# A change to a kernel

A Trainium2 kernel in Tile. Each change is traced through the code before it is run; then its result is given, and at the end why.

## The inputs

From the reference program:

~~~python
kernel_name = 'mk_adj_resnorm_d2_adj_64_8d294f'
def setup_inputs(seed: int = 0):
    np.random.seed(seed)
    _w = jnp.asarray
    def _rec_inputs():
        import jax
        import jax.numpy as jnp
        _gk = jax.random.key(seed)
        x = -0.006082 + 1.001 * jax.random.normal(jax.random.fold_in(_gk, 1), (128, 128, 64), jnp.float32)
        _a = jax.random.bernoulli(jax.random.fold_in(_gk, 2), 0.03125, (128, 128, 128))
        _a = jnp.logical_or(_a, jnp.swapaxes(_a, -1, -2))
        _a = jnp.logical_or(_a, jnp.eye(128, dtype=bool))
        _af = _a.astype(jnp.float32)
        _af = _af * jax.random.uniform(jax.random.fold_in(_gk, 3), (128, 128, 128), jnp.float32, 0.05, 4.42607)
        adj = _af
        return x, adj
    x, adj = _rec_inputs()
    def _L0_gnn_setup():
        import jax, jax.numpy as jnp
        import numpy as np
        key = jax.random.key(seed)
        ks = jax.random.split(key, 6)
        B, N, F, H, O = (2, 512, 64, 192, 64)
        x = jax.random.normal(ks[0], (B, N, F), dtype=jnp.float32)
        adj = jax.random.normal(ks[1], (B, N, N), dtype=jnp.float32)
        W1 = jax.random.normal(ks[2], (2 * F, H), dtype=jnp.float32) * (1.0 / np.sqrt(2 * F))
        b1 = jax.random.normal(ks[3], (H,), dtype=jnp.float32) * 0.02
        W2 = jax.random.normal(ks[4], (H, O), dtype=jnp.float32) * (1.0 / np.sqrt(H))
        b2 = jax.random.normal(ks[5], (O,), dtype=jnp.float32) * 0.02
        return {'x': x, 'adj': adj, 'W1': W1, 'b1': b1, 'W2': W2, 'b2': b2}
    _L0_gnn_all = _L0_gnn_setup()
    _L0_gnn_in = {k: v for k, v in _L0_gnn_all.items() if k in ('W1', 'b1', 'W2', 'b2', )}
    del _L0_gnn_all
    def _L1_gnn_setup():
        import jax, jax.numpy as jnp
        import numpy as np
        key = jax.random.key(seed)
        ks = jax.random.split(key, 8)
        B, N, D, H, O = (4, 4096, 64, 128, 64)
        feat = jax.random.normal(ks[0], (B, N, D), dtype=jnp.float32)
        adj = jax.random.uniform(ks[1], (B, N, N), dtype=jnp.float32)
        def lin(k, fan_in, fan_out):
            k1, k2 = jax.random.split(k)
            bound = 1.0 / np.sqrt(fan_in)
            W = jax.random.uniform(k1, (fan_in, fan_out), minval=-bound, maxval=bound, dtype=jnp.float32)
            b = jax.random.uniform(k2, (fan_out,), minval=-bound, maxval=bound, dtype=jnp.float32)
            return (W, b)
        W1, b1 = lin(ks[2], D, H)
        W2, b2 = lin(ks[3], H, H)
        W3, b3 = lin(ks[4], H, O)
        return {'feat': feat, 'adj': adj, 'W1': W1, 'b1': b1, 'W2': W2, 'b2': b2, 'W3': W3, 'b3': b3}
    _L1_gnn_all = _L1_gnn_setup()
    _L1_gnn_in = {k: v for k, v in _L1_gnn_all.items() if k in ('W1', 'b1', 'W2', 'b2', 'W3', 'b3', )}
    del _L1_gnn_all
    return {
        "x": x,
        "adj": adj,
        "L0_gnn_W1": _L0_gnn_in["W1"],
        "L0_gnn_b1": _L0_gnn_in["b1"],
        "L0_gnn_W2": _L0_gnn_in["W2"],
        "L0_gnn_b2": _L0_gnn_in["b2"],
        "L1_gnn_W1": _L1_gnn_in["W1"],
        "L1_gnn_b1": _L1_gnn_in["b1"],
        "L1_gnn_W2": _L1_gnn_in["W2"],
        "L1_gnn_b2": _L1_gnn_in["b2"],
        "L1_gnn_W3": _L1_gnn_in["W3"],
        "L1_gnn_b3": _L1_gnn_in["b3"],
    }
~~~

## The kernel

This version passes the check below. Parts that the changes do not touch are left out, as marked.

~~~python
from contextlib import ExitStack
import concourse.bass as bass
import concourse.tile as tile
from concourse import mybir
from concourse.masks import make_identity
from concourse._compat import with_exitstack
F32 = mybir.dt.float32
BF16 = mybir.dt.bfloat16
I32 = mybir.dt.int32
AF = mybir.ActivationFunctionType
OP = mybir.AluOpType
AX = mybir.AxisListType
# ... lines 13 to 17 left out
def gnn_kernel(ctx: ExitStack, tc: tile.TileContext, x, adj, w1, b1, w2, b2,
               v1, c1, v2, c2, v3, c3, out):
    nc = tc.nc
    B, N, F = x.shape
    H = w1.shape[1]
    O = w2.shape[1]
    H1 = v1.shape[1]
    P = 128
    HB = H // 3
    assert N == P and 2 * F == P and 2 * HB == P and H == 3 * HB and H1 == P and O == F and B % 4 == 0
    NP = B // 2
    LAY, E = [], 0
# ... lines 30 to 37 left out
    def const(shape, dt, name):
        return cpool.tile(shape, dt, name=name)
    degs = const([P, B], F32, "degs")
    with ExitStack() as fast:
        loads = fast.enter_context(tc.tile_pool(name="loads", bufs=8))
        prep = fast.enter_context(tc.tile_pool(name="prep", bufs=5))
        work = fast.enter_context(tc.tile_pool(name="work", bufs=5))
        ps_e = fast.enter_context(tc.tile_pool(name="ps_e", bufs=1, space=bass.MemoryType.PSUM))
        ps_m = fast.enter_context(tc.tile_pool(name="ps_m", bufs=1, space=bass.MemoryType.PSUM))
# ... lines 47 to 49 left out
class Flow:
# ... lines 51 to 60 left out
        self.mode = ""
# ... lines 62 to 76 left out
    def give(self, bank, event):
        self.free.append((event[0], bank))
    def _ready(self, step):
        engine, cost, after, banks, fn = step
        t = 0.0
        for ev in after:
# ... lines 83 to 95 left out
    def _switch(self, engine, mode):
        return self.CHANGE.get((self.mode, self._kind(mode)), 0.0) if engine == "PE" else 0.0
    def _rank(self, th):
        return th[0], th[1]
    def run(self):
        while self.threads:
# ... lines 102 to 105 left out
            else:
                t, th = min(ready, key=lambda r: (r[0], *self._rank(r[1])))
                first = th[4][0].split()[0].partition(":")[0]
                near = t + (self.NEAR_PE if first == "PE" else self.NEAR)
# ... lines 110 to 114 left out
            if banks:
                if not self.under_way:
                    self.free.sort(key=lambda f: f[0])
                args = [self.free.pop(0)[1] for _ in range(banks)]
            for e in engine.split():
                e, _, mode = e.partition(":")
                self.clock[e] = t + cost
                if e == "PE":
                    self.mode = self._kind(mode)
            fn(*args)
            self._next(th, ([t + cost + self.LAG], *args))
def sparse(tc, env):
    g = type("env", (), dict(env))
    nc, P, N, F, H, O, HB, H1, NP, E = (
# ... lines 129 to 137 stand in the diff
    AHEAD = 4
    DUE = {
        "prepare": (-43.06, -42.93, -39.21, -39.08, -35.87),
        "sort_x": (-26.76, -10.46, -10.33, -3.14, -3.02, 2.5, 2.63, 2.76, 2.89),
        "sort_mask": (-26.12, -25.99, -25.86, -23.42, -23.29, -23.16, -13.67, -13.28, -13.03,
                      -12.77, -2.63, -2.25, -1.99, -1.73),
        "turn": (-36.9, -36.77),
        "project_c": (-32.15, -29.32, -29.2, -29.07, -28.94, -4.17, -4.04),
        "finish": (12.64, 19.44, 19.57, 21.62, 21.75, 21.88, 22.01, 28.04, 28.17, 29.2, 33.56,
                   33.69, 33.82, 34.71, 43.31, 43.44, 44.47, 44.6, 46.52, 46.65, 48.06, 48.19,
                   59.87),
        "unit": [(-1.48, 0.96, 1.09), (2.12, 2.25, 2.37), (3.02, 3.14, 3.27), (3.66, 3.79, 3.91),
                 (4.68, 4.81, 4.94), (5.07, 5.2, 5.33), (5.97, 6.1, 6.22), (6.35, 6.48, 6.61),
                 (7.25, 11.61, 11.74)],
# ... lines 152 to 155 left out
    def begin_thread(name, p, gen):
        flow.start(ROUND * p, DUE[name], gen)
    def event(*key):
        return EV.setdefault(key, [])
    def happened(ev, *key):
        event(*key)[:] = ev
# ... lines 162 to 169 left out
    HALVES = (slice(0, P // 2), slice(P // 2, P))
    def tiled(out, lhsT, rhs, **kw):
        for h in HALVES:
            nc.tensor.matmul(out[h], lhsT[:, h], rhs, **kw)
    def upper(t):
        return t.bitcast(BF16).rearrange("p (n two) -> p n two", two=2)[:, :, 1]
    def flat(t):
        return t.rearrange("p s n -> p (s n)")
    const, temp = g.const, g.const
    SP = [0.7]
    def queued(cost):
        SP[0] = max(SP[0], max(flow.clock.values(), default=0.0)) + cost
        return [SP[0] + 2.6]
    def fetch(t, src):
        nc.sync.dma_start(t, src)
    ident = const([P, P], F32, "ident")
    identb = const([P, P], BF16, "identb")
    onesb = const([P, 2 * P], BF16, "onesb")
    mhalf = const([P, 2], F32, "mhalf")
    mone = const([P, 1], F32, "mone")
    small = const([P, P], BF16, "small")
    mtwo = const([P, HB], BF16, "mtwo")
    iotb = const([P, P], BF16, "iotb")
    iotf = const([P, P], F32, "iotf")
    prefix = const([P, P], BF16, "prefix")
    tie = const([P, P], BF16, "tie")
    jcol = const([P, 2], F32, "jcol")
    slotc = const([P, E], BF16, "slotc")
    srow = const([P, 3, P], F32, "srow")
    srow2 = const([P, P], BF16, "srow2")
    w1s = temp([P, 2, H], F32, "w1s")
    w2s = temp([P, 3, O], F32, "w2s")
# ... lines 202 to 209 stand in the diff
    v3s = const([P, O], F32, "v3s")
    b2r = const([P, O], F32, "b2r")
    b2p = const([P, O], BF16, "b2p")
    NR = 2 * O
    rows = temp([P, NR], F32, "rows")
    rowp = const([P, NR], BF16, "rowp")
    c3p = rowp
    cc = const([P, 6], F32, "cc")
    mean = temp([P, 2], F32, "mean")
    scratch = [temp([P, NR], BF16, "hi"), flat(work.tile([P, 3, N], F32, name="hm", bufs=4)), temp([P, NR], BF16, "mid"),
               temp([P, NR], BF16, "low")]
    first = const([P, NB], F32, "first")
    hit = const([P, NB], F32, "hit")
    bad = const([P, 1], BF16, "bad")
# ... lines 224 to 230 stand in the diff
    def op(engine, cost, fn, name, *after):
        ev, = yield (engine, cost, made(*after), 0, fn)
        happened(ev, "const", name)
    def halves(queue, t, src, ap):
        for s in range(2):
            queue.dma_start(t[s * F:(s + 1) * F],
                            bass.AP(tensor=src.tensor, offset=src.offset, ap=ap))
    def arrive():
        def fetch_w():
            halves(nc.scalar, w1s, g.w1, [[H, F], [F * H, 2], [1, H]])
            halves(nc.scalar, w2s, g.w2, [[O, HB], [HB * O, 3], [1, O]])
            nc.scalar.activation(mean[:, 0:1], mone, AF.Exp)
        yield from op("ACT", 4.1, fetch_w, "w2")
# ... lines 244 to 249 stand in the diff
        happened(queued(0.5), "const", "b2")
    def arrive_late():
        fetch(v2s, g.v2)
        fetch(v3s, g.v3)
        for s in range(2):
            fetch(v1d[s * F:(s + 1) * F], g.v1)
        for k, c in enumerate((g.c1, g.c2)):
            fetch(cc[:, 2 + k:3 + k], c.rearrange("(h one) -> h one", one=1))
        fetch(rows.rearrange("p (t n) -> p t n", t=2),
              bass.AP(tensor=g.c3.tensor, offset=g.c3.offset, ap=[[0, P], [0, 2], [1, O]]))
        happened(queued(2.2), "const", "v")
        happened([queued(1.6)[0] + 3.0], "const", "c")
    def parts(row, to, n):
        hi, rest, mid, low = (t[:, :n] for t in scratch)
        return [("hi", lambda e: e.tensor_copy(hi, row)),
                ("rest", lambda e: e.tensor_sub(rest, row, hi)),
                ("mid", lambda e: e.tensor_copy(mid, rest)),
                ("low", lambda e: e.tensor_sub(low, rest, mid))] + [
                    (f"{i}", lambda e, i=i, t=t: e.tensor_copy(to[32 * i:32 * i + 1, :],
                                                               t[32 * i:32 * i + 1, :]))
                    for i, t in enumerate((hi, mid, low))]
    def consts_pool():
# ... lines 272 to 283 left out
        flow.start(0.1, [0.0], consts_prefix(below))
        flow.start(DUE["sort_x"][0], [0.0], consts_slots())
    def consts_slots():
        v = nc.gpsimd
        iota = dict(allow_small_or_imprecise_dtypes=True)
        for i, (base, n, p0, p1, s) in enumerate(LAY):
# ... lines 290 to 296 left out
        yield from op("POOL", 0.2, lambda: v.memset(b2p, 0.0), "b2p0")
        for s in range(2):
            yield from op("POOL", 0.3, lambda: v.memset(v1p[:, s], 0.0), f"v1p0{s}")
    def consts_prefix(below):
        v = nc.vector
        below, pre0 = below[:, :N], below[:, N:]
        yield from op("DVE", 0.2, lambda: v.tensor_scalar(pre0, below, 0.0, None, op0=OP.is_ge),
                      "pre0", "below")
        yield from op("DVE", 0.2, lambda: v.scalar_tensor_tensor(
            prefix, below, 0.0, pre0, op0=OP.is_gt, op1=OP.add), "prefix", "pre0")
    def consts_dve():
        v = nc.vector
        yield from op("DVE", 0.2, lambda: v.memset(small, 1.0 / P), "small")
        yield from op("DVE", 0.3, lambda: v.memset(onesb, 1.0), "onesb")
        yield from op("DVE", 0.2, lambda: v.tensor_copy(identb, ident), "identb", "ident")
        yield from op("DVE", 0.15, lambda: v.tensor_scalar(jcol, jcol, 1.0 / P, None, op0=OP.mult),
# ... lines 313 to 319 stand in the diff
        yield from op("DVE", 0.1, lambda: v.memset(mtwo, -2.0), "mtwo")
        def scale():
            for p0, p1, s in BLOCKS:
# ... lines 323 to 329 stand in the diff
        yield from op("DVE", 0.25, lambda: v.tensor_scalar(wc[:, 0:H], w1s[:, 1], -1.0, None,
                                                           op0=OP.mult), "wc0", "w1")
        def transpose(t):
            for c in range(3):
                nc.tensor.transpose(t[:HB, c * P:(c + 1) * P], wc[:, c * HB:(c + 1) * HB], ident)
        ev, t = yield ("PE", 0.9, made("wc0", "ident"), 1, transpose)
        ev, = yield ("DVE", 0.5, [ev], 0, lambda: v.tensor_copy(
            wt.rearrange("h c k -> h (c k)"), t[:HB, :3 * P]))
        flow.give(t, ev)
        def product(t):
            for c in range(3):
                nc.tensor.matmul(t[:, :O], wt[:, c, :], w2s[:HB, c, :],
                                 start=(c == 0), stop=(c == 2))
        ev, t = yield ("PE", 1.0, [ev] + made("w2"), 1, product)
        ev, = yield ("DVE", 0.2, [ev], 0, lambda: v.tensor_scalar(wc[:, H:H + O], t[:, :O], 0.5,
                                                                  None, op0=OP.mult))
# ... lines 346 to 358 stand in the diff
            yield from op("POOL", 0.25, lambda: fn(nc.gpsimd), "b2" + name, *last)
            last = ["b2" + name]
        happened(event("const", "b22"), "const", "b2p")
    def consts_banks():
        def fill():
            for t in edges:
                for k in range(2):
                    nc.tensor.matmul(t[:, 2 * k * P:2 * (k + 1) * P], identb, onesb,
                                     start=(k == 0), stop=(k == 1))
        yield from op("PE", 1.7, fill, "banks", "identb", "onesb")
    def consts_late():
        v = nc.vector
# ... lines 371 to 377 stand in the diff
                nc.scalar.copy(v1p[s * F:(s + 1) * F, s, :], v1d[s * F:(s + 1) * F])
        yield from op("ACT", 0.6, v1diag, "v1p", "v", "v1p01")
        onesf = temp([P, P], F32, "onesf")
        yield from op("DVE", 0.2, lambda: v.memset(onesf, 1.0), "onesf")
        def sums(t):
            nc.tensor.matmul(t[:, O:O + 1], v2s, onesf[:, 0:1], start=True, stop=True)
            nc.tensor.matmul(t[:, :O], onesf, v3s, start=True, stop=True)
        ev, t = yield ("PE", 0.6, made("onesf", "v", "c"), 1, sums)
        c3 = rows[:, :O]
        ev, = yield ("DVE", 0.2, [ev], 0, lambda: v.tensor_sub(cc[:, 3:4], cc[:, 3:4], t[:, O:O + 1]))
        ev, = yield ("DVE", 0.2, [ev], 0, lambda: v.tensor_scalar(cc[:, 0:2], cc[:, 2:4], -1.0, None, op0=OP.mult))
        ev, = yield ("DVE", 0.2, [ev], 0, lambda: v.tensor_copy(cc[:, 4:6], cc[:, 2:4]))
        ev, = yield ("DVE", 0.2, [ev], 0, lambda: v.tensor_scalar(cc[:, 2:4], cc[:, 2:4], 1.0, None, op0=OP.add))
        happened(ev, "const", "cc")
        ev, = yield ("DVE", 0.2, [ev], 0, lambda: v.tensor_sub(c3, c3, t[:, :O]))
        flow.give(t, ev)
        for k, w in enumerate((v3s, c3)):
            m = mean[:, k:k + 1]
            for fn in (lambda: v.tensor_reduce(m, w, AX.X, OP.add),
                       lambda: v.tensor_scalar(m, m, 1.0 / O, None, op0=OP.mult),
                       lambda: v.tensor_scalar(w, w, m, None, op0=OP.subtract)):
                ev, = yield ("DVE", 0.2, [ev], 0, fn)
        ev, = yield ("DVE", 0.2, [ev], 0, lambda: v.tensor_copy(rows[:, O:], c3))
        happened(ev, "const", "v3s")
        happened(ev, "const", "rows")
        last = ["rows", "rowp0", "b2p"]
# ... lines 404 to 406 left out
        happened(event("const", "row2"), "const", "rowp")
    def load(p):
        ADJ[p] = loads.tile([P, 2, N], F32, name="adj")
        nc.sync.dma_start(ADJ[p], g.adj[2 * p:2 * p + 2].rearrange("b j k -> j b k"))
        XX[p] = loads.tile([P, 2, F], F32, name="xx", bufs=14)
        nc.sync.dma_start(XX[p], g.x[2 * p:2 * p + 2].rearrange("b j f -> j b f"))
    def prepare(p):
# ... lines 414 to 421 left out
        ev, = yield ("DVE", 0.54, [event("load", p)], 0, count)
# ... lines 423 to 427 left out
        ev, = yield ("POOL PORT", 0.32, [ev] + made("jcol"), 0, keys)
        def spread(key):
            for s in range(2):
                tiled(key[:, s * N:(s + 1) * N], degb[:, s:s + 1].to_broadcast([P, P]),
                      identb, start=True, stop=True)
        ev, key = yield ("PE:t", 0.12, [ev] + made("identb"), 1, spread)
# ... lines 434 to 440 left out
        ev, = yield ("DVE", 0.54, [ev] + made("tie"), 0, rank)
        flow.give(key, ev)
# ... lines 443 to 445 left out
                nc.vector.tensor_scalar(perm[:, s, :], iotf, pos[:, s:s + 1], None, op0=OP.is_equal)
        ev, = yield ("DVE PORT", 0.3, [ev] + made("iotf"), 0, permute)
        begin_thread("sort_x", p, sort_x(p, ev))
        begin_thread("sort_mask", p, sort_mask(p, ev))
    def sort_x(p, ev):
        d, xx, perm = S[p], XX[p], S[p]["perm"]
        def sort(xps):
            for s in range(2):
                nc.tensor.matmul(xps[s * F:(s + 1) * F, :N], xx[:, s, :], perm[:, s, :],
                                 start=True, stop=True)
        ev, xps = yield ("PE:t", 0.28, [ev], 1, sort)
        xsT = prep.tile([P, N], F32, name="xsT")
        ev, = yield ("ACT", act(N), [ev], 0, lambda: nc.scalar.copy(xsT, xps[:, :N]))
        flow.give(xps, ev)
# ... lines 460 to 495 stand in the diff
        ev, = yield ("POOL PORT", 1.05, [ev, evs], 0, lambda: nc.gpsimd.tensor_sub(corr, ea, sa))
        happened(ev, "corr", p)
    def sort_mask(p, ev):
        d, a, perm = S[p], ADJ[p], S[p]["perm"]
        def sort(t):
            for s in range(2):
                tiled(t[:, s * N:(s + 1) * N], d["mk"][:, s, :], upper(perm[:, s, :]),
                      start=True, stop=True)
            for s in range(2):
                tiled(t[:, (2 + s) * N:(3 + s) * N], upper(perm[:, s, :]), identb,
                      start=True, stop=True)
        ev, t = yield ("PE:t", 0.22, [ev], 1, sort)
        mtp = d["mtp"] = prep.tile([P, 2, N], BF16, name="mtp", bufs=7)
        permT = d["permT"] = prep.tile([P, 2, N], F32, name="permT", bufs=7)
        evm, = yield ("ACT", act(2 * N), [ev], 0, lambda: nc.scalar.copy(flat(mtp), t[:, :2 * N]))
        happened(evm, "mtp", p)
        ev, = yield ("ACT", act(2 * N), [ev], 0, lambda: nc.scalar.copy(flat(permT), t[:, 2 * N:]))
        flow.give(t, ev)
        happened(ev, "permT", p)
        ev, vps = yield ("PE:t", 0.12, [evm] + made("prefix"), 1,
                         lambda vps: tiled(vps[:, :2 * N], prefix, flat(mtp),
                                           start=True, stop=True))
        vp = prep.tile([P, 2, N], BF16, name="vp")
        ev, = yield ("ACT", act(2 * N), [ev], 0, lambda: nc.scalar.copy(flat(vp), vps[:, :2 * N]))
        flow.give(vps, ev)
        oh = d["oh"] = prep.tile([P, 2 * E], BF16, name="oh", bufs=5)
        for i, (base, n, p0, p1, sl) in enumerate(LAY):
            w = p1 - p0
            c = slice(base, base + n)
            ev, = yield ("DVE PORT", 0.08 + n / 960, [ev] + made("slotc"), 0,
                         lambda: nc.vector.tensor_tensor(
                             oh[:, 2 * base:2 * (base + n)].rearrange("p (b s w) -> p b s w", b=2, w=w),
                             vp[:, :, p0:p1].rearrange("p b (o w) -> p b o w", o=1)
                             .to_broadcast([P, 2, sl, w]),
                             slotc[:, c].rearrange("p (b s w) -> p b s w", b=1, w=w)
                             .to_broadcast([P, 2, sl, w]),
                             op=OP.is_equal))
            happened(ev, "oh", p, i)
    def turn(p):
        d, a, xx = S[p], ADJ[p], XX[p]
        def transpose(t):
            for s in range(2):
                nc.tensor.transpose(t[:, s * N:(s + 1) * N], a[:, s, :], ident)
            nc.tensor.transpose(t[:, 2 * N:3 * N], flat(xx), ident)
        ev, t = yield ("PE:x", 0.33, [event("load", p)] + made("ident"), 1, transpose)
        turned = d["turned"] = prep.tile([P, 3, N], F32, name="turned", bufs=9)
        ev, = yield ("ACT", act(3 * N), [ev], 0,
                     lambda: nc.scalar.copy(flat(turned), t[:, :3 * N]))
        flow.give(t, ev)
        happened(ev, "turned", p)
        begin_thread("project_c", p, project_c(p, ev))
    def project_c(p, ev):
        d = S[p]
        cols = H + O
        def project(*cps):
            for s in range(2):
                k = slice(s * F, (s + 1) * F)
# ... lines 553 to 561 stand in the diff
        d["cp"] = lambda i, s, c: low[:, s, c] if i == 2 else upper((cf, rest)[i][:, s, :])[:, c]
        hi = []
        for s in range(2):
            e, = yield ("ACT", act(cols), [ev], 0,
                        lambda: nc.scalar.copy(cf[:, s, :], cps[s][:, :cols]))
            hi.append(e)
        for s in range(2):
            ev, = yield ("DVE", dve(cols), [hi[s]], 0,
                         lambda: nc.vector.tensor_sub(rest[:, s, :], cps[s][:, :cols],
                                                      upper(cf[:, s, :])))
            flow.give(cps[s], ev)
        ev, = yield ("POOL PORT", 1.12, [ev], 0,
                     lambda: nc.gpsimd.tensor_sub(flat(low), flat(rest), upper(flat(rest))))
        happened(ev, "cp", p)
    LATE = NP - 1
    def norm(p, yps, ev, name, rest, shift):
        y = work.tile([P, 2, O], F32, name="y", bufs=6)
        ev, = yield ("DVE", dve(2 * O), [ev], 0,
                     lambda: nc.vector.tensor_add(flat(y), yps[:, :2 * O], flat(rest)))
        flow.give(yps, ev)
        st = work.tile([P, 2, 3], F32, name="st", bufs=12)
        ev, = yield ("DVE", 0.2, [ev], 0,
                     lambda: nc.vector.bn_stats(st.rearrange("p s t -> p (s t)"),
                                                y.rearrange("p s f -> p f s")))
        ve = work.tile([P, 2], F32, name="ve", bufs=12)
        rs = work.tile([P, 2], F32, name="rs", bufs=12)
        o = work.tile([P, 2, F], F32, name=name, bufs=6)
        def variance(v):
            v.tensor_scalar(ve, st[:, :, 2], 1.0 / F, EPS, op0=OP.mult, op1=OP.add)
        def power():
            nc.gpsimd.tensor_tensor(rs, ve, mhalf, op=OP.pow)
        def both(t):
            return t.rearrange("p (s o) -> p s o", o=1).to_broadcast([P, 2, F])
        def scale():
            t = y
            if shift:
                nc.gpsimd.tensor_sub(o, y, st[:, :, 1:2].to_broadcast([P, 2, F]))
                t = o
            nc.gpsimd.tensor_tensor(o, t, both(rs), op=OP.mult)
        def apply(v, s):
            if shift:
                v.tensor_scalar(o[:, s, :], y[:, s, :], st[:, s, 1:2], rs[:, s:s + 1],
                                op0=OP.subtract, op1=OP.mult)
            else:
                v.tensor_scalar(o[:, s, :], y[:, s, :], rs[:, s:s + 1], None, op0=OP.mult)
        if p < LATE:
            ev, = yield ("POOL", 1.1, [ev] + made("mhalf"), 0,
# ... lines 609 to 611 left out
        ev, = yield ("DVE", 0.1, [ev], 0, lambda: variance(nc.vector))
        ev, = yield ("POOL", 0.7, [ev] + made("mhalf"), 0, power)
        if shift:
            ev, = yield ("DVE", 0.4, [ev], 0, lambda: [apply(nc.vector, s) for s in range(2)])
        else:
            have = ev
            ev, = yield ("ACT", 0.3, [have], 0,
                         lambda: nc.scalar.activation(o[:, 0, :], y[:, 0, :], AF.Identity,
                                                      bias=0.0, scale=rs[:, 0:1]))
            evv, = yield ("DVE", 0.2, [have], 0, lambda: apply(nc.vector, 1))
            ev = [max(ev[0], evv[0])] + ev[1:] + evv[1:]
        return o, ev
    def elu(p, zb, ev, name, k):
        z = zb[:, :2 * N]
        c = cc[:, k:k + 1]
        zev = ev
        r = work.tile([P, 2 * N], F32, name="r", bufs=3)
        ev, = yield ("ACT", act(2 * N, 1), [ev] + made("cc"), 0,
                     lambda: nc.scalar.activation(r, z, AF.Relu, bias=c, scale=-1.0))
        e = work.tile([P, 2 * N], F32, name="e", bufs=5)
        ev, = yield ("ACT", act(2 * N), [ev], 0,
                     lambda: nc.scalar.activation(e, r, AF.Exp, scale=-1.0))
        h = work.tile([P, 2 * N], F32, name=name)
        if p < LATE:
            up = work.tile([P, 2 * N], F32, name="up", bufs=3)
            evr, = yield ("ACT", act(2 * N, 1), [zev] + made("cc"), 0,
                          lambda: nc.scalar.activation(up, z, AF.Relu, bias=cc[:, 4 + k:5 + k]))
            flow.give(zb, evr)
            ev, = yield ("POOL PORT", 0.64, [ev, evr], 0, lambda: nc.gpsimd.tensor_add(h, up, e))
            return h, ev
        ev, = yield ("DVE", dve(2 * N), [ev], 0,
                     lambda: nc.vector.scalar_tensor_tensor(h, z, cc[:, 2 + k:3 + k], e, op0=OP.add,
                                                            op1=OP.max))
        flow.give(zb, ev)
        return h, ev
    def overflow():
        v, B = nc.vector, 2 * NP
        over = slotc[:, :NB * B].rearrange("p (n b) -> p n b", n=NB)
        def before():
            for i, (p0, p1, sl) in enumerate(BLOCKS):
                v.memset(first[:, i:i + 1], float(p0))
        ev, = yield ("DVE", 0.5, [[0.0]], 0, before)
# ... lines 654 to 658 left out
        def rows_over(t):
            for i in range(NB):
                nc.tensor.matmul(t[:B, i:i + 1], over[:, i, :], onesb[:, 0:1], start=True, stop=True)
        ev, t = yield ("PE", 0.6, [ev], 1, rows_over)
        ev, = yield ("DVE", 0.1, [ev], 0, lambda: v.tensor_tensor(hit[:B], t[:B, :NB], first[:B],
                                                                  op=OP.is_gt))
        flow.give(t, ev)
        ev, = yield ("DVE", 0.1, [ev], 0, lambda: v.tensor_reduce(bad[:B], hit[:B], AX.X, OP.max))
        ev, t = yield ("PE", 0.1, [ev], 1, lambda t: nc.tensor.matmul(
            t[:1, :B], bad[:B], identb[:B, :B], start=True, stop=True))
        ev, = yield ("DVE", 0.2, [ev], 0, lambda: v.tensor_reduce(
            count, t[:1, :B].rearrange("o (n s) -> o n s", s=2), AX.X, OP.max))
        ev, = yield ("DVE", 0.2, [ev], 0, lambda: v.tensor_reduce(some, t[:1, :B], AX.X, OP.max))
        flow.give(t, ev)
    def finish(p):
        d, xx = S[p], XX[p]
        hm = work.tile([P, 3, N], F32, name="hm", bufs=4)
        late = p >= LATE
        ev, = yield ("DVE PORT" if late else "POOL PORT", 0.47 if late else 1.05,
                     [event("corr", p)] + [event("sums", p, i) for i in range(NB)], 0,
# ... lines 679 to 691 stand in the diff
        if p == NP - 1:
            due = DUE["finish"]
            flow.start(ROUND * p, [due[4]] * 4 + [due[8], due[12], due[12], due[14], due[15], due[15]],
                       overflow())
        def unsort(t):
            for s in range(2):
                tiled(t[:, s * O:(s + 1) * O], d["permT"][:, s, :], ys[:, s * O:(s + 1) * O],
                      start=True, stop=True)
        ev, t = yield ("PE:t", 0.22, [ev, event("permT", p)], 1, unsort)
        x1, ev = yield from norm(p, t, ev, "x1", xx, True)
        def aggregate(t):
            for s in range(2):
                nc.tensor.matmul(t[s * F:(s + 1) * F, :N], x1[:, s, :], d["turned"][:, s, :],
                                 start=True, stop=True)
        ev, t = yield ("PE:t", 0.22, [ev, event("turned", p)], 1, aggregate)
        agg = work.tile([P, N], F32, name="agg")
        ev, = yield ("ACT", act(N), [ev], 0, lambda: nc.scalar.copy(agg, t[:, :N]))
        flow.give(t, ev)
        def hidden1(zb):
            for s in range(2):
                tiled(zb[:, s * N:(s + 1) * N], v1p[:, s, :], agg, start=True, stop=True)
        ev, zb = yield ("PE:t", 0.43, [ev] + made("v1p"), 1, hidden1)
        h1, ev = yield from elu(p, zb, ev, "h1", 0)
        def hidden2(zb):
            tiled(zb[:, :2 * N], v2s, h1, start=True, stop=True)
        ev, zb = yield ("PE:t", 0.43, [ev], 1, hidden2)
        h2, ev = yield from elu(p, zb, ev, "h2", 1)
        def last(t):
            tiled(t[:, :2 * O], onesb[:, :P], c3p, start=True, stop=False)
            for s in range(2):
                tiled(t[:, s * O:(s + 1) * O], h2[:, s * N:(s + 1) * N], v3s,
                      start=False, stop=(s == 1))
        ev, t = yield ("PE:t", 0.3, [ev] + made("rowp", "v3s"), 1, last)
        o, ev = yield from norm(p, t, ev, "o", x1, False)
        nc.sync.dma_start(g.out[2 * p:2 * p + 2].rearrange("b j f -> j b f"), o)
    units = [(p, i) for p in range(NP) for i in range(NB)]
    def unit(u, ev):
        p, i = units[u]
        d = S[p]
        base, n, p0, p1, sl = LAY[i]
        w = p1 - p0
        e = edges[u % NE][:, :3 * n]
        ev, = yield ("ACT", 0.09 + 3 * n / 1200,
                     [ev, event("aj", p)] + made("banks"), 0,
                     lambda: nc.scalar.copy(
                         e.rearrange("p (c s w) -> p c s w", c=3, w=w),
                         d["aj"][:, :, p0:p1].rearrange("p c (o w) -> p c o w", o=1)
                         .to_broadcast([P, 3, sl, w])))
        def gather():
# ... lines 741 to 749 stand in the diff
        ev, = yield ("PE:t", 0.03 + 0.0037 * n, [ev, event("cp", p), event("oh", p, i)], 0, gather)
        def reduce():
            if "sums" not in d:
                d["sums"] = work.tile([P, 3, N], F32, name="sums")
            nc.vector.tensor_reduce(d["sums"][:, :, p0:p1],
                                    e.rearrange("p (c s w) -> p c w s", c=3, w=w),
                                    AX.X, OP.add, apply_absolute_value=True)
        ev, = yield ("DVE", 0.07 + 3 * n / 960, [ev], 0, reduce)
        happened(ev, "sums", p, i)
        return ev
    def begin(p):
        if p < NP:
            load(p)
            happened(queued(1.0), "load", p)
# ... lines 764 to 766 left out
    def begin_unit(u, ev):
        p, i = units[u]
        flow.start(ROUND * p, DUE["unit"][i], lane(u, ev))
    def lane(u, ev):
# ... lines 771 to 775 left out
        ev = yield from unit(u, ev)
        if u + NE < len(units):
            begin_unit(u + NE, ev)
# ... lines 779 to 783 left out
    flow.start(-101.0, [0.0], arrive())
    flow.start(-100.0, [0.0], consts_pool())
    flow.start(-99.0, [0.0], consts_dve())
    flow.start(-98.0, [0.0], consts_w())
    flow.start(-97.0, [0.0], consts_wad())
    flow.start(DUE["sort_x"][2], [0.0], consts_b2())
    flow.start(-95.0, [0.0], consts_banks())
    flow.start(0.0, DUE["consts_late"], consts_late())
    for k in range(NE):
        begin_unit(k, [0.0])
    arrive_late()
    flow.run()
    return K
def dense(tc, env):
    g = type("env", (), {**env, **env["K"]})
    nc, P, N, F, H, O, HB, H1, NP, B = (
        g.nc, g.P, g.N, g.F, g.H, g.O, g.HB, g.H1, g.NP, g.B)
    ident, identb, onesb = g.ident, g.identb, g.onesb
# ... lines 802 to 804 left out
    ps_e = ctx.enter_context(tc.tile_pool(name="dps_e", bufs=2, space=bass.MemoryType.PSUM))
    ps_m = ctx.enter_context(tc.tile_pool(name="dps_m", bufs=3, space=bass.MemoryType.PSUM))
    def tile_(shape, dt, name):
        return pool.tile(shape, dt, name="d_" + name)
    def misc():
        return ps_m.tile([P, 512], F32, name="d_m")
    JG = 4
    NG = N // (2 * JG)
    def constants():
        selt = tile_([2, P], F32, "selt")
        nc.gpsimd.iota(selt.rearrange("p (s m) -> p s m", s=2), pattern=[[-1, 2], [0, HB]],
                       base=0, channel_multiplier=1, allow_small_or_imprecise_dtypes=True)
        sel = tile_([2, P], BF16, "sel")
        nc.vector.tensor_scalar(sel, selt, 0.0, BIG, op0=OP.is_equal, op1=OP.mult)
        agg = tile_([P, N], F32, "agg")
        wcd = tile_([P, 3, P], F32, "wcd")
        nc.vector.memset(wcd, 0.0)
        for s in range(2):
# ... lines 823 to 829 stand in the diff
        for s in range(2):
            nc.vector.bn_stats(st[:, s, :], y[:, s, :])
        for s in range(2):
            nc.vector.bn_aggr(mv[:, s, :], st[:, s, :])
        ve = tile_([P, 2], F32, "ve")
        nc.gpsimd.tensor_scalar(ve, mv[:, :, 1], EPS, None, op0=OP.add)
        rs = tile_([P, 2], F32, "rs")
        nc.gpsimd.tensor_tensor(rs, ve, g.mhalf, op=OP.pow)
        o = tile_([P, 2, F], F32, name)
        for s in range(2):
            nc.vector.tensor_scalar(o[:, s, :], y[:, s, :], mv[:, s, 0:1], rs[:, s:s + 1],
                                    op0=OP.subtract, op1=OP.mult)
        return o
    def elu(z, name, k):
        c = g.cc[:, k:k + 1]
        r = tile_([P, 2 * N], F32, "r")
        nc.scalar.activation(r, z, AF.Relu, bias=c, scale=-1.0)
        e = tile_([P, 2 * N], F32, "e")
        nc.scalar.activation(e, r, AF.Exp, scale=-1.0)
# ... lines 849 to 855 stand in the diff
        xx = tile_([P, 2, F], F32, "xx")
        nc.sync.dma_start(xx, g.x[rows].rearrange("b j f -> j b f"))
        mk = tile_([P, 2, N], BF16, "mk")
        nc.vector.tensor_scalar(mk, a, 0.0, -1.0, op0=OP.is_gt, op1=OP.add)
        mrow = tile_([2, N, N], BF16, "mrow")
        for s in range(2):
            nc.sync.dma_start(mrow[s:s + 1], mk[:, s, :])
        deg = tile_([P, 2], F32, "deg")
        nc.vector.tensor_reduce(deg, mk, AX.X, OP.add)
        nc.vector.tensor_scalar(deg, deg, float(N), None, op0=OP.add)
        t = misc()
        nc.tensor.transpose(t[:, 0:N], xx.rearrange("p s f -> p (s f)"), ident)
        xT = tile_([P, N], F32, "xT")
        nc.scalar.copy(xT, t[:, 0:N])
        def project(ws):
            t = misc()
            for c in range(3):
                nc.tensor.matmul(t[:, c * N:(c + 1) * N], ws[:, c, :], xT, start=True, stop=True)
            return t[:, :3 * N].rearrange("p (c n) -> p c n", c=3)
        cps = project(wcd)
        cp = tile_([P, 3, 3, N], BF16, "cp")
        nc.scalar.copy(cp[:, 0], cps)
        r1 = tile_([P, 3, N], F32, "r1")
# ... lines 879 to 885 stand in the diff
        t = misc()
        for s in range(2):
            nc.tensor.transpose(t[:, s * N:(s + 1) * N], a[:, s, :], ident)
        adjT = tile_([P, 2, N], F32, "adjT")
        nc.vector.tensor_copy(adjT.rearrange("p s n -> p (s n)"), t[:, :2 * N])
        hm = tile_([P, 3, N], F32, "hm")
        for c in range(3):
            for q in range(NG):
                j0 = q * 2 * JG
                e = ps_e.tile([P, 2 * JG, N], F32, name="d_e")
                for b in range(2):
                    k = slice(b * JG, (b + 1) * JG)
                    nc.tensor.matmul(e[:, k], sel, mrow[:, j0 + b * JG:j0 + (b + 1) * JG, :],
                                     start=True, stop=False)
                    for i in range(3):
                        nc.tensor.matmul(e[:, k], identb,
                                         cp[:, i, c:c + 1, :].to_broadcast([P, JG, N]),
                                         start=False, stop=(i == 2))
                jk = junk.tile([P, 2 * JG, N], F32, name="d_jk")
                js = slice(j0, j0 + 2 * JG)
                nc.vector.tensor_tensor(jk, e, aj[:, c, js].rearrange("p (j o) -> p j o", o=1)
                                        .to_broadcast([P, 2 * JG, N]), op=OP.add)
                nc.scalar.activation(jk, jk, AF.Relu)
                nc.vector.tensor_reduce(hm[:, c, js], jk, AX.X, OP.add)
        nc.vector.tensor_scalar(hm, hm, 2.0, None, op0=OP.mult)
# ... lines 911 to 917 stand in the diff
                                           t[:, s * O:(s + 1) * O], op0=OP.mult, op1=OP.add)
        nc.gpsimd.tensor_add(y, y, xx)
        x1 = norm(y, "x1")
        t = misc()
        for s in range(2):
            nc.tensor.matmul(t[s * F:(s + 1) * F, :N], x1[:, s, :], adjT[:, s, :],
                             start=True, stop=True)
        nc.scalar.copy(agg, t[:, :N])
        z = misc()[:, :2 * N]
        for s in range(2):
            nc.tensor.matmul(z[:, s * N:(s + 1) * N], g.v1p[:, s, :], agg,
                             start=True, stop=True)
        h1 = elu(z, "h1", 0)
        z = misc()[:, :2 * N]
        nc.tensor.matmul(z, g.v2s, h1, start=True, stop=True)
        h2 = elu(z, "h2", 1)
        t = misc()[:, :2 * O]
        nc.tensor.matmul(t, onesb[:, :P], g.c3p,
                         start=True, stop=False)
        nc.tensor.matmul(t, ident, x1.rearrange("p s o -> p (s o)"), start=False, stop=False)
        for s in range(2):
            nc.tensor.matmul(t[:, s * O:(s + 1) * O], h2[:, s * N:(s + 1) * N], g.v3s,
                             start=False, stop=(s == 1))
        y2 = tile_([P, 2, O], F32, "y2")
# ... lines 942 to 944 left out
    with tc.If(nc.values_load(g.some, min_val=0, max_val=P) > 0):
        consts = constants()
        with tc.For_i(0, NP, 1) as p:
            with tc.If(nc.values_load(g.count[:, bass.ds(p, 1)], min_val=0, max_val=P) > 0):
                pair(p, *consts)
# ... lines 950 to 952 left out
def kernel(**inputs):
# ... lines 954 to 964 left out
    for i, (shape, dtype) in enumerate(_OUTS):
# ... lines 966 to 972 left out
~~~

## The check

Each version is built for the chip and then run in the instruction-level simulator with its race detector on. The run must end, and the outputs must be finite and agree with the reference within bounds. A version can fail by a data race, a semaphore race, a deadlock, NaN or inf, wrong values, a read of memory that it has not written, or a refusal by the build. The simulator fills memory that was never written with NaN and refuses most reads of bytes that still belong to an earlier tile. Tile gives a tile its slot at its first write; tiles of one tag take their slots in the order in which the code first writes them, while other ready work may be reordered; a deadlock over slots is found when the kernel is built.

## Change 1, to the kernel above

~~~diff
--- before.py
+++ after.py
@@ -129,9 +129,9 @@
         g.nc, g.P, g.N, g.F, g.H, g.O, g.HB, g.H1, g.NP, g.E)
     LAY, NB = g.LAY, g.NB
     loads, prep, work, ps_m = g.loads, g.prep, g.work, g.ps_m
-    NE = 4
+    NE = 3
     edges = [g.ps_e.tile([P, 512], F32, name=f"e{i}") for i in range(NE)]
-    flow = Flow([ps_m.tile([P, 512], F32, name=f"m{i}") for i in range(4)])
+    flow = Flow([ps_m.tile([P, 512], F32, name=f"m{i}") for i in range(5)])
     ADJ, XX, S = {}, {}, {}
     EV = {}
     ROUND = 11.1651
@@ -202,8 +202,10 @@
     b1c = const([P, 3], F32, "b1c")
     wt = work.tile([P, 3, N], F32, name="sums")[:HB]
     wc = const([P, H + O], F32, "wc")
-    wad = const([P, 3, P], F32, "wad")
-    w2d = const([P, 3, 2, O], F32, "w2d")
+    wa = const([P, H], F32, "wa")
+    b1n = const([P, 2], F32, "b1n")
+    w2h = const([P, O], F32, "w2h")
+    w2t = const([P, 2, O], F32, "w2t")
     v1d = temp([P, H1], F32, "v1d")
     v1p = const([P, 2, H1], F32, "v1p")
     v2s = const([P, H1], F32, "v2s")
@@ -224,7 +226,7 @@
     count = const([1, NP], I32, "count")
     some = const([1, 1], I32, "some")
     K = dict(count=count, some=some, ident=ident, identb=identb, onesb=onesb, mhalf=mhalf, mone=mone,
-             b1c=b1c, wc=wc, wad=wad, w2d=w2d, v1p=v1p, v2s=v2s, v3s=v3s, b2r=b2r, cc=cc,
+             b1c=b1c, wc=wc, wa=wa, w2s=w2s, v1p=v1p, v2s=v2s, v3s=v3s, b2r=b2r, cc=cc,
              c3p=c3p)
     def made(*names):
         return [event("const", name) for name in names]
@@ -244,6 +246,10 @@
         happened([4.0], "const", "w1")
         happened([5.0], "const", "w2")
     def arrive_next():
+        fetch(b1n[:, 0:1], bass.AP(tensor=g.b1.tensor, offset=g.b1.offset, ap=[[1, P], [1, 1]]))
+        for s in range(2):
+            fetch(b1n[s * HB:(s + 1) * HB, 1:2],
+                  bass.AP(tensor=g.b1.tensor, offset=g.b1.offset + P, ap=[[1, HB], [1, 1]]))
         halves(nc.sync, b1c, g.b1, [[1, HB], [HB, 3]])
         fetch(b2r, bass.AP(tensor=g.b2.tensor, offset=g.b2.offset, ap=[[0, P], [1, O]]))
         happened(queued(1.4), "const", "b1")
@@ -313,7 +319,6 @@
                       "jcol", "jcol0")
         yield from op("DVE", 0.15, lambda: v.tensor_scalar(tie, iotb, 1.0 / P, None, op0=OP.mult),
                       "tie", "iotb")
-        yield from op("DVE", 0.4, lambda: v.memset(wad, 0.0), "wad0")
         flow.start(DUE["sort_x"][0], [0.0], consts_more())
     def consts_more():
         v = nc.vector
@@ -323,7 +328,7 @@
                 v.memset(srow2[:, p0:p1], 2.0 * s)
         yield from op("DVE", 0.6, scale, "srow2")
         yield from op("DVE", 0.1, lambda: v.memset(mhalf, -0.5), "mhalf")
-        yield from op("DVE", 0.4, lambda: v.memset(w2d, 0.0), "w2d0")
+        yield from op("DVE", 0.4, lambda: v.memset(w2t, 0.0), "w2d0")
         yield from op("DVE", 0.2, lambda: v.memset(rowp, 0.0), "rowp0")
     def consts_w():
         v = nc.vector
@@ -346,13 +351,7 @@
         flow.give(t, ev)
         happened(ev, "const", "wc")
     def consts_wad():
-        def diag():
-            for s in range(2):
-                k = slice(s * F, (s + 1) * F)
-                nc.vector.tensor_add(wad[k, :, s * HB:(s + 1) * HB],
-                                     w1s[k, 0].rearrange("k (c h) -> k c h", c=3),
-                                     w1s[k, 1].rearrange("k (c h) -> k c h", c=3))
-        yield from op("DVE", 0.6, diag, "wad", "w1", "wad0")
+        yield from op("DVE", 0.3, lambda: nc.vector.tensor_add(wa, w1s[:, 0], w1s[:, 1]), "wad", "w1")
     def consts_b2():
         last = ["b2", "b2p0"]
         for name, fn in parts(b2r, b2p, O):
@@ -371,7 +370,8 @@
         def w2diag():
             for s in range(2):
                 h = slice(s * HB, (s + 1) * HB)
-                v.tensor_scalar(w2d[h, :, s, :], w2s[h], 0.5, None, op0=OP.mult)
+                v.tensor_scalar(w2h[h], w2s[h, s], 0.5, None, op0=OP.mult)
+                v.tensor_scalar(w2t[h, s], w2s[h, 2], 0.5, None, op0=OP.mult)
         yield from op("DVE", 0.5, w2diag, "w2d", "w2", "w2d0")
         def v1diag():
             for s in range(2):
@@ -460,36 +460,42 @@
         yield from project_a(p, xsT, ev)
     def project_a(p, xsT, ev):
         d = S[p]
-        def project(aps):
-            for c in range(3):
-                tiled(aps[:, c * N:(c + 1) * N], wad[:, c, :], xsT, start=True, stop=True)
-        ev, aps = yield ("PE:t", 0.66, [ev] + made("wad"), 1, project)
+        def project(a0, a1):
+            for t, s, c, h, at in ((a0, 0, 0, 0, 0), (a0, 0, 1, 1, 0), (a1, 1, 0, 0, 0),
+                                   (a1, 1, 1, 1, 0), (a0, 0, 2, 0, N), (a1, 1, 2, 1, N)):
+                k = slice(s * F, (s + 1) * F)
+                nc.tensor.matmul(t[HALVES[h], at:at + N], wa[k, c * HB:(c + 1) * HB], xsT[k],
+                                 start=True, stop=True)
+        ev, a0, a1 = yield ("PE:r", 0.45, [ev] + made("wad"), 2, project)
         aj = d["aj"] = prep.tile([P, 3, N], F32, name="aj", bufs=6)
         def bias():
-            for c in range(3):
-                nc.scalar.activation(aj[:, c, :], aps[:, c * N:(c + 1) * N], AF.Identity,
-                                     bias=b1c[:, c:c + 1])
-        ev, = yield ("ACT", 0.77, [ev] + made("b1"), 0, bias)
-        flow.give(aps, ev)
+            for c, t in enumerate((a0, a1)):
+                nc.scalar.activation(aj[:, c, :], t[:, :N], AF.Identity, bias=b1n[:, 0:1])
+            for h, t in zip(HALVES, (a0, a1)):
+                nc.scalar.activation(aj[h, 2, :], t[h, N:2 * N], AF.Identity, bias=b1n[h, 1:2])
+        ev, = yield ("ACT", 1.0, [ev] + made("b1"), 0, bias)
+        flow.give(a0, ev)
+        flow.give(a1, ev)
         happened(ev, "aj", p)
         have = ev
         sa = prep.tile([P, 3, N], F32, name="sa", bufs=3)
         evs, = yield ("POOL PORT", 1.0, [have] + made("srow"), 0, lambda: nc.gpsimd.tensor_mul(sa, aj, srow))
         def short(eb):
             mtp = d["mtp"]
-            for s in range(2):
-                nc.tensor.matmul(eb[s * HB:(s + 1) * HB, :N], small[:, :HB], srow2,
+            for h in HALVES:
+                nc.tensor.matmul(eb[h, :3 * N].rearrange("p (c n) -> p c n", c=3), small[:, :HB],
+                                 srow2.rearrange("p (c n) -> p c n", c=1).to_broadcast([P, 3, N]),
                                  start=True, stop=False)
-            for s in range(2):
-                nc.tensor.matmul(eb[s * HB:(s + 1) * HB, :N], mtwo, mtp[:, s, :],
-                                 start=False, stop=True)
-        ev, eb = yield ("PE:t", 0.13, [have, event("mtp", p)] + made("srow2", "small", "mtwo"), 1,
+            for h in HALVES:
+                nc.tensor.matmul(eb[h, :2 * N], mtwo, flat(mtp), start=False, stop=False)
+            for s, h in enumerate(HALVES):
+                nc.tensor.matmul(eb[h, 2 * N:3 * N], mtwo, mtp[:, s, :], start=False, stop=True)
+        ev, eb = yield ("PE:t", 0.33, [have, event("mtp", p)] + made("srow2", "small", "mtwo"), 1,
                         short)
         ea = prep.tile([P, 3, N], F32, name="ea", bufs=3)
         ev, = yield ("DVE", dve(3 * N), [ev], 0,
                      lambda: nc.vector.scalar_tensor_tensor(
-                         ea, aj, 0.0, eb[:, :N].rearrange("p (c n) -> p c n", c=1)
-                         .to_broadcast([P, 3, N]),
+                         ea, aj, 0.0, eb[:, :3 * N].rearrange("p (c n) -> p c n", c=3),
                          op0=OP.max, op1=OP.mult))
         flow.give(eb, ev)
         corr = d["corr"] = prep.tile([P, 3, N], F32, name="corr", bufs=7)
@@ -553,9 +559,11 @@
                 for h in HALVES:
                     nc.tensor.matmul(cps[s][h, :cols], d["turned"][k, 2, h], wc[k, :],
                                      start=True, stop=False)
+        ev, *cps = yield ("PE:r", 0.43, [ev] + made("wc"), 2, project)
+        def bias():
             for s in range(2):
                 tiled(cps[s][:, H:cols], onesb[:, :P], b2p, start=False, stop=True)
-        ev, *cps = yield ("PE:r PE:t", 0.6, [ev] + made("wc", "b2p", "onesb"), 2, project)
+        ev, = yield ("PE:t", 0.06, [ev] + made("b2p", "onesb"), 0, bias)
         cf = prep.tile([P, 2, cols], F32, name="cf", bufs=6)
         rest = prep.tile([P, 2, cols], F32, name="rest", bufs=6)
         low = prep.tile([P, 2, cols], BF16, name="low", bufs=6)
@@ -679,13 +687,14 @@
                      lambda: (nc.vector if late else nc.gpsimd).tensor_sub(hm, d["sums"], d["corr"]))
         def project(yb):
             cp, mtp = d["cp"], d["mtp"]
-            for c in range(3):
-                tiled(yb[:, :2 * O], hm[:, c, :], flat(w2d[:, c]), start=(c == 0), stop=False)
+            tiled(yb[:, :2 * O], hm[:, 2, :], flat(w2t), start=True, stop=False)
+            for s in range(2):
+                tiled(yb[:, s * O:(s + 1) * O], hm[:, s, :], w2h, start=False, stop=False)
             for s in range(2):
                 for i in range(3):
                     tiled(yb[:, s * O:(s + 1) * O], mtp[:, s, :], cp(i, s, slice(H, H + O)),
                           start=False, stop=(s == 1 and i == 2))
-        ev, yb = yield ("PE:t", 0.85, [ev] + made("w2d"), 1, project)
+        ev, yb = yield ("PE:t", 0.65, [ev] + made("w2d"), 1, project)
         ys = work.tile([P, 2 * O], F32, name="ys")
         ev, = yield ("ACT", act(2 * O), [ev], 0, lambda: nc.scalar.copy(ys, yb[:, :2 * O]))
         flow.give(yb, ev)
@@ -741,9 +750,10 @@
             cp, oh = d["cp"], d["oh"]
             for k in range(3):
                 for c in range(3):
-                    for s in range(2):
-                        nc.tensor.matmul(e[s * HB:(s + 1) * HB, c * n:(c + 1) * n],
-                                         cp(k, s, slice(c * HB, (c + 1) * HB)),
+                    for h in range(2):
+                        s, chunk = (c, h) if c < 2 else (h, 2)
+                        nc.tensor.matmul(e[HALVES[h], c * n:(c + 1) * n],
+                                         cp(k, s, slice(chunk * HB, (chunk + 1) * HB)),
                                          oh[:, 2 * base + s * n:2 * base + (s + 1) * n],
                                          start=False, stop=(k == 2), skip_group_check=True)
         flow.under_way = u < len(units) - 14
@@ -823,7 +833,16 @@
             k = slice(s * F, (s + 1) * F)
             nc.vector.tensor_copy(wcd[k, :, s * HB:(s + 1) * HB],
                                   g.wc[k, 0:H].rearrange("k (c h) -> k c h", c=3))
-        return sel, agg, wcd
+        wad = tile_([P, 3, P], F32, "wad")
+        nc.vector.memset(wad, 0.0)
+        w2d = tile_([P, 3, 2, O], F32, "w2d")
+        nc.vector.memset(w2d, 0.0)
+        for s in range(2):
+            k = slice(s * F, (s + 1) * F)
+            nc.vector.tensor_copy(wad[k, :, s * HB:(s + 1) * HB],
+                                  g.wa[k].rearrange("k (c h) -> k c h", c=3))
+            nc.vector.tensor_scalar(w2d[k, :, s, :], g.w2s[k], 0.5, None, op0=OP.mult)
+        return sel, agg, wcd, wad, w2d
     def norm(y, name):
         st = tile_([P, 2, 6], F32, "st")
         mv = tile_([P, 2, 2], F32, "mv")
@@ -849,7 +868,7 @@
         h = tile_([P, 2 * N], F32, name)
         nc.vector.scalar_tensor_tensor(h, z, g.cc[:, 2 + k:3 + k], e, op0=OP.add, op1=OP.max)
         return h
-    def pair(p, sel, agg, wcd):
+    def pair(p, sel, agg, wcd, wad, w2d):
         rows = bass.ds(2 * p, 2)
         a = tile_([P, 2, N], F32, "adj")
         nc.sync.dma_start(a, g.adj[rows].rearrange("b j k -> j b k"))
@@ -879,7 +898,7 @@
         nc.vector.tensor_sub(r1, cps, cp[:, 0])
         nc.gpsimd.tensor_copy(cp[:, 1], r1)
         nc.gpsimd.tensor_sub(cp[:, 2], r1, cp[:, 1])
-        aps = project(g.wad)
+        aps = project(wad)
         aj = tile_([P, 3, N], F32, "aj")
         for c in range(3):
             nc.scalar.activation(aj[:, c, :], aps[:, c, :], AF.Identity, bias=g.b1c[:, c:c + 1])
@@ -911,7 +930,7 @@
         y = tile_([P, 2, O], F32, "y")
         t = misc()
         for c in range(3):
-            nc.tensor.matmul(t[:, :2 * O], hm[:, c, :], g.w2d[:, c].rearrange("p s o -> p (s o)"),
+            nc.tensor.matmul(t[:, :2 * O], hm[:, c, :], w2d[:, c].rearrange("p s o -> p (s o)"),
                              start=(c == 0), stop=(c == 2))
         for s in range(2):
             nc.vector.scalar_tensor_tensor(y[:, s, :], g.b2r, deg[:, s:s + 1],
~~~

### Trace

1. The hunks, in order.
- `NE` goes from 4 to 3 and the `flow` banks from 4 to 5, in PSUM pools `ps_e` and `ps_m`.
- `wad` and `w2d` give way to `wa` [128,192], `b1n` [128,2], `w2h` [128,64], `w2t` [128,2,64].
- `K` exports `wa` and `w2s`.
- `arrive_next` gains three DMAs into `b1n`.
- The `wad` memset is removed. The "w2d0" memset now clears `w2t`.
- `consts_wad` becomes one add into `wa`.
- `w2diag` writes `w2h` and `w2t`.
- `project_a` takes two banks `a0`, `a1`. `bias` and `short` follow a new layout and `eb` grows to 3N columns.
- `project_c` splits its bias matmuls into a second step.
- `finish.project` uses `w2t` and `w2h`.
- `gather` remaps (s, chunk).
- `dense` builds its own `wad` and `w2d`.

2. PSUM total: 3 + 5 tiles of [128,512] fp32, 2 KiB per partition each, is 8 banks, the total before the change. `units` advance by `u + NE` and use `edges[u % NE]`, so a lane keeps its bank: lane 1 runs u = 1, 4, 7, always on `e1`. `consts_banks` loops over `edges` and sets the written bits of all 512 columns: `start=(k == 0)` on columns 0:256, then 256:512.

3. New layout of `aj`: slot 0 is graph 0 with hidden 0..127 on the partitions, slot 1 is graph 1 with hidden 0..127, slot 2 is hidden 128..191 with graph 0 on the low half and graph 1 on the high half. The six tuples:
- (a0,s0,c0,h0,0): `a0[0:64, 0:128]`, graph 0, hidden 0..63.
- (a0,s0,c1,h1,0): `a0[64:128, 0:128]`, hidden 64..127.
- The two `a1` tuples do this for graph 1, with k = 64:128.
- (a0,0,2,0,N): `a0[0:64, 128:256]`. (a1,1,2,1,N): `a1[64:128, 128:256]`.

`halves` loads the same `w1` rows into both partition halves of `w1s`, so `wa[k]` is Wa+Wb for either k. `xsT[k]` holds graph s, written by `sort` to `xps[s*F:(s+1)*F]`.

4. Do two row tiles share a bank? The Trainium skill, "PSUM — Partial Sum Buffer", states that different row tiles may not write one bank at once. Every tuple on `a0` has s = 0 (rows 0:64), and every tuple on `a1` has s = 1 (rows 64:128), so each bank has one row tile. The fifth matmul's `start=True` clears bits on `a0` quadrants 0 and 1 but not data, and none of the six accumulates.

5. `bias` reads `t[:, :N]` of both banks, `a0[0:64, N:2N]` and `a1[64:128, N:2N]`, exactly the regions of step 3. The unwritten quarters are never read. `b1n[:,0]` is b1[0..127] by `[[1,P],[1,1]]`. `b1n[half,1]` is b1[128..191] by offset +P and count 64, the last index being 191 = H−1. All four operands `aj[h,2,:]`, `t[h,…]`, `b1n[h,1:2]` sit on the same partitions h. These are tile accesses, so the DMA writes precede the reads by Tile's dependencies.

6. `short` on `eb`, trip by trip:
- First loop: h0 then h1, each `start=True`, output [64,3,128] = 384 columns, under 512, moving `srow2` repeated three times with step 0. The halves lie in quadrants 0-1 and 2-3, so the second start leaves the first's bits set.
- Second loop adds `mtwo`ᵀ·`flat(mtp)` to columns 0:256. Slot 0 gets graph 0, slot 1 graph 1, on both halves, as the layout needs.
- Third loop adds graph s on half s at columns 256:384, as slot 2 needs.

All bits in 0:384 were set by the first loop, so each later write adds. Each half has one start and one stop, the stop last. The view `(c n)` of a contiguous slice is unit-stride.

7. Does `srow` still fit `aj`? `srow` is written in lines left out. `srow2` is filled per column block `p0:p1` over all partitions, and `corr = ea − sa` is elementwise in the layout of `aj`. The printed lines show no dependence of the slot count on chunk or graph.

8. `project_c`: could the split let another matmul touch `cps` between the steps? The banks are returned only by `flow.give(cps[s], ev)` after `rest`, so no other thread holds them. Bits set by the `start=True` matmuls on each half persist, and the bias adds on columns 192:256. The bias matmuls span all 128 rows while `project` used row tiles k. Bank `cps[s]` gets row tile s and then a full-row matmul that overlaps those rows, and the Trainium skill, "TensorE: Matmul & The Clock Gate", states that matmuls start and end in program order. Another thread's matmuls falling in between write other banks. `bias` closes over `cps`, which the `ev, *cps = yield` line binds before the call.

9. `gather`: c=0 gives (s=0, chunk=h), c=1 gives (s=1, chunk=h), c=2 gives (s=h, chunk=2). Output `e[HALVES[h], c*n:(c+1)*n]` for c=1, h=1 is graph 1, hidden 64..127, with the `oh` columns of s=1. That agrees with step 3. The copy of `aj` into `e` precedes it, and the adds rely on the bits of step 2.

10. `finish.project`: `w2s[:, c]` holds W2 rows c·64..c·64+63 in both halves. `w2h[h] = 0.5·w2s[h, s]` gives partitions 0:64 rows 0..63 and partitions 64:128 rows 64..127, fully written. `w2t[h, s]` is rows 128..191 on the diagonal, and the rest is zero from the memset that "w2d" waits on. The first `tiled` has `start=True` on columns 0:128 of each half and contracts `hm[:,2,:]`: column block s picks graph s. Then `hm[:, s, :]`·`w2h` adds to block s. The total covers all 192 hidden units per graph. Operands are fp32 on both sides.

11. Removed waits: "wad0" went with its memset, and `wa` is written whole from `w1s`, which `arrive` loads first. The event name "wad" survives for `made("wad")`.

12. Can banks run dry? Two steps now ask for two banks, of five. A thread holding `a0`, `a1` returns them after `bias`, before asking for `eb`, so none waits for a bank while holding one. The readiness test in `_ready` is left out.

13. `dense`: `w2s` comes from `temp`, and `const, temp = g.const, g.const` keeps it in `cpool`, alive after `fast`. `wad[k,:,s*HB:…]` from `wa[k]` and `w2d[k,:,s,:]` from `w2s[k]` reproduce the removed block diagonals, each after its memset, inside the same `tc.If` as their readers. `b1c` is still fetched. Constants shrink by 3072 − 1544 bytes. The `dense` pool grows by two 1536-byte tiles times a `bufs` that is left out.

14. Weighing: the layout agrees across `project`, `bias`, `short`, `gather` and `finish`, every new tile is written before it is read, and the bank count stays 8. The riskiest new access is the pair of row-tiled streams in `project_a`, closed by the tuples that tie s = 0 to `a0` and s = 1 to `a1`. Next come the partial accumulations in `short`, closed by the full-width `start=True` loop. The forecast is a pass.

Verdict before the run: it passes the check (chance of passing: 80 in 100).

### Result

The version passed the check.

## Why change 1 passed

A near version failed with a data race:

~~~text
PsumBankConflict: PSUM bank conflict (core 0): PE WRITE(m1_80) and the earlier PE WRITE(m1_80) both use PSUM bank 4, partitions 64-95, and nothing orders them: the earlier instruction is PE instruction #165 and engine PE is only synchronized with PE instructions through #148. PSUM collision: two Tensor Engine matmuls from different row tiles (stationary operands at SBUF partitions 0 and 64, tiling mode 64x64) write the same PSUM bank quadrant (partitions 64-127 and 64-127) without ordering. The PE array runs different row tiles of one tiling mode concurrently; on trn2 this is NRT error 1004 (PSUM_COLLISION) at 4 or more fp32 columns per matmul and silently wrong sums at 1-2 columns.
[cut]
~~~

From that version to this one:

~~~diff
--- before.py
+++ after.py
@@ -463,5 +463,5 @@
         def project(a0, a1):
             for t, s, c, h, at in ((a0, 0, 0, 0, 0), (a0, 0, 1, 1, 0), (a1, 1, 0, 0, 0),
-                                   (a1, 1, 1, 1, 0), (a0, 0, 2, 0, N), (a0, 1, 2, 1, N)):
+                                   (a1, 1, 1, 1, 0), (a0, 0, 2, 0, N), (a1, 1, 2, 1, N)):
                 k = slice(s * F, (s + 1) * F)
                 nc.tensor.matmul(t[HALVES[h], at:at + N], wa[k, c * HB:(c + 1) * HB], xsT[k],
@@ -470,8 +470,9 @@
         aj = d["aj"] = prep.tile([P, 3, N], F32, name="aj", bufs=6)
         def bias():
-            for c, (t, at, k) in enumerate(((a0, 0, 0), (a1, 0, 0), (a0, N, 1))):
-                nc.scalar.activation(aj[:, c, :], t[:, at:at + N], AF.Identity,
-                                     bias=b1n[:, k:k + 1])
-        ev, = yield ("ACT", 0.77, [ev] + made("b1"), 0, bias)
+            for c, t in enumerate((a0, a1)):
+                nc.scalar.activation(aj[:, c, :], t[:, :N], AF.Identity, bias=b1n[:, 0:1])
+            for h, t in zip(HALVES, (a0, a1)):
+                nc.scalar.activation(aj[h, 2, :], t[h, N:2 * N], AF.Identity, bias=b1n[h, 1:2])
+        ev, = yield ("ACT", 1.0, [ev] + made("b1"), 0, bias)
         flow.give(a0, ev)
         flow.give(a1, ev)
~~~

The change holds because every bank written in `project_a` receives one row tile only. Tuples with s = 0 take `wa[k, …]` from partitions 0:64 and write `a0`. Tuples with s = 1 take partitions 64:128 and write `a1`.

The easiest place to break is chunk 2, whose two halves belong to different graphs. `(a1, 1, 2, 1, N)` keeps graph 1's half on `a1`, and `bias` reads it there as `t[h, N:2 * N]`.

The near version had `(a0, 1, 2, 1, N)`, so one activation could read all of chunk 2 from `a0`. That matmul writes `a0[64:128, 128:256]` from the row tile at partition 64. `(a0, 0, 1, 1, 0)` writes `a0[64:128, 0:128]` from the row tile at partition 0. These two are likely the message's pair on `m1_80`: stationary operands at 0 and 64, output partitions 64-127. Their columns are disjoint, and that does not help.

The rule comes from the message and from the Trainium skill, "PSUM — Partial Sum Buffer", which agree: different row tiles of one tiling mode may not write one bank × quadrant unsynchronised. On trn2 this gives error 1004 or wrong sums. Neither version was run on a chip.

The trace in hindsight. Step 4 decided it: s = 0 goes to `a0` and s = 1 to `a1`, one row tile per bank.

Step 5 miscounts: "All four operands" names three, `aj[h,2,:]`, `t[h,…]` and `b1n[h,1:2]`.

Step 8 closed the `cps` question on program order. The near run shows that order does not separate row tiles of one tiling mode on one bank × quadrant. The bias matmuls use all 128 rows, likely outside the message's "one tiling mode"; on a chip this is not run.

Steps 7 (`srow`), 12 (`_ready`) and 13 (`bufs`) rested on left-out lines. The pass settles `srow`, bank supply and space for this check. It does not show that the `dense` branch under `tc.If` executed.

To carry over. When a change replaces block-diagonal 128-row matmuls with 64-row ones, list each matmul's stationary start partition, PSUM bank and output quadrants. Check that no bank × quadrant gets unsynchronised writes from two row tiles of one tiling mode, even at disjoint columns.
